# A change to a kernel

A Trainium2 kernel in raw Bass. Each change is traced through the code before it is run; then its result is given, and at the end why.

## The inputs

The reference program's inputs, by name, type and shape:

~~~text
x: float32 [2, 512, 128]
cond_1024: float32 [2, 128]
mask_BxSxSx11_ik0: int32 [2, 512, 512, 11]
L0_cond_W_self: float32 [128, 256]
L0_cond_b_self: float32 [128]
L0_cond_w_bias: float32 [11]
L0_cond_b_bias: float32 []
L0_cond_Wq: float32 [2, 128, 128]
L0_cond_bq: float32 [2, 128]
L0_cond_Wk: float32 [2, 128, 128]
L0_cond_bk: float32 [2, 128]
L0_cond_Wout: float32 [2, 16, 8, 128]
L0_cond_bout: float32 [2, 128]
L1_cond_W_ada: float32 [128, 768]
L1_cond_b_ada: float32 [768]
L1_cond_scale1: float32 [128]
L1_cond_W_qkv: float32 [128, 384]
L1_cond_b_qkv: float32 [384]
L1_cond_W_out: float32 [128, 128]
L1_cond_b_out: float32 [128]
L1_cond_scale2: float32 [128]
L1_cond_W_ff1: float32 [128, 512]
L1_cond_b_ff1: float32 [512]
L1_cond_W_ff2: float32 [512, 128]
L1_cond_b_ff2: float32 [128]
L2_cond_Wm: float32 [128, 768]
L2_cond_bm: float32 [768]
L2_cond_Lam_re: float32 [32]
L2_cond_Lam_im: float32 [32]
L2_cond_B_re: float32 [32, 128]
L2_cond_B_im: float32 [32, 128]
L2_cond_C_re: float32 [128, 32]
L2_cond_C_im: float32 [128, 32]
L2_cond_D_diag: float32 [128]
L2_cond_log_step: float32 [32]
L2_cond_Wc: float32 [128, 256]
L2_cond_bc: float32 [256]
L2_cond_W1: float32 [128, 512]
L2_cond_b1: float32 [512]
L2_cond_W2: float32 [512, 128]
L2_cond_b2: float32 [128]
L3_cond_g1: float32 [128]
L3_cond_g2: float32 [128]
L3_cond_w_qkv: float32 [128, 384]
L3_cond_b_qkv: float32 [384]
L3_cond_w_ao: float32 [128, 128]
L3_cond_b_ao: float32 [128]
L3_cond_w_fc: float32 [128, 1024]
L3_cond_b_fc: float32 [1024]
L3_cond_w_fo: float32 [512, 128]
L3_cond_b_fo: float32 [128]
L3_cond_w_t1: float32 [128, 256]
L3_cond_b_t1: float32 [256]
L3_cond_w_t2: float32 [128, 512]
L3_cond_b_t2: float32 [512]
~~~

## The kernel

This version passes the check below. Parts that the changes do not touch are left out, as marked.

~~~python
from contextlib import ExitStack
import concourse.bass as bass
from concourse import mybir
F32 = mybir.dt.float32
BF16 = mybir.dt.bfloat16
I32 = mybir.dt.int32
ALU = mybir.AluOpType
ACT = mybir.ActivationFunctionType
X_AXIS = mybir.AxisListType.X
P = 128
B, T, D = 2, 512, 128
NB = T // P
NT = B * NB
L, M0 = 11, 20
H0, H1, H3 = 16, 8, 16
# ... lines 16 to 19 left out
D1 = D // H1
D3 = D // H3
PAD = 32
G3 = 4
NG3 = H3 // G3
NIT = B * NG3
UNITS = 2 * NIT
NROW = 9 * D3
AUG = 96
NEG = -9000000000000000.0
ROUND = 1.5 * 2.0 ** 23
ROUND12 = 1.5 * 2.0 ** 11
TWO_PI = 6.283185307179586
TURN = (6.28125, 0.0019350051879882812, 3.0199159819e-07)
W0 = dict(ident=P, wsv=P, wsq=P, wq=2 * P, wk=2 * P, wo=2 * P, kmask0=H0, vmask0=NC0 * H0,
          bself=1, bq0=2, bk0=2, bout0=2, cond=2, steps_hi=T // 16, steps_lo=16,
# ... lines 36 to 42 stand in the diff
ROWS = dict(wbias0=L, bbias0=1, rgate=4 * P, rqkv1=3 * P, rout1=P, rff2_1=P, rff2_2=P, rqkv3=3 * P,
            rao=P, rfo=P)
def build_program(nc, w0, wm, w1, w2, w3, rows, xt_in, adj_in, out, q_scr, k_scr):
    with ExitStack() as ctx:
        sems = {}
        def sem(name):
            if name not in sems:
                sems[name] = ctx.enter_context(nc.semaphore(name))
            return sems[name]
        def sb(name, shape, dt=F32):
            return ctx.enter_context(nc.sbuf_tensor(name, shape, dt))
        def arena(name, words):
            return [sb(name, [P, words]), 0]
        def carve(a, shape, dt=F32):
            n = 1
            for k in shape[1:]:
                n *= k
            words = n if dt in (F32, I32) else n // 2
            v = a[0][0:shape[0], a[1]:a[1] + words]
            a[1] += words
            if dt is not F32:
                v = v.bitcast(dt)
            names = "abcd"[:len(shape) - 1]
            if len(names) > 1:
                v = v.rearrange(f"p ({' '.join(names)}) -> p {' '.join(names)}",
                                **{c: k for c, k in zip(names, shape[1:])})
            return v
        packed = {}
        tiles = {}
        for tag, spec in (("w0", W0), ("wm", WM), ("w1", W1), ("w2", W2), ("w3", W3), ("rw", ROWS)):
            n = sum(spec.values())
            tiles[tag] = sb(tag + "_sb", [P, n])
            at = 0
            for name, width in spec.items():
                packed[name] = tiles[tag][:, at:at + width]
                at += width
        def W(name):
            return packed[name]
        ident = W("ident")
        attn = arena("attn", 23 * 1024)
# ... lines 83 to 127 left out
        bres = sb("bres", [P, 3, B, P])
        X = sb("X", [P, NT, P])
        Xb = sb("Xb", [P, NT, P])
        st = sb("st", [P, NT, 6])
        mv = sb("mv", [P, NT, 2])
        msq = sb("msq", [P, NT])
        var = sb("var", [P, NT])
        rstd = sb("rstd", [P, NT])
        mhalf = sb("mhalf", [P, NT])
        xn = sb("xn", [P, NT, P])
        early[1] = 0
        qk = carve(early, [P, NT, 2 * P])
        hT = carve(early, [P, B * T])
# ... lines 141 to 149 stand in the diff
        otok = carve(attn, [P, NT, P])
        mx1 = sb("mx1", [P, 2, H1])
        rc1 = sb("rc1", [P, 2, H1])
        attn[1] = 0
        v3 = carve(attn, [P, NIT, NB, G3, PAD])
        qa = [carve(attn, [P, G3, T], BF16) for j in range(2)]
        ka = [carve(attn, [P, G3, T], BF16) for j in range(2)]
        split = carve(attn, [P, 2 * B, 3, T], BF16)
        res3 = carve(attn, [P, 2 * B, T])
        tail = attn[1]
        p3 = carve(attn, [P, 2, 2, NB, T])
        o3 = carve(attn, [P, NB, NIT, G3 * D3])
        mlp[1] = 0
        vg = [carve(mlp, [P, NB, G3, PAD]) for j in range(2)]
# ... lines 164 to 171 left out
        attn[1] = tail
        rt1 = carve(attn, [P, NT, 2 * P])
        rt2 = carve(attn, [P, NT, 2 * P])
# ... lines 175 to 180 left out
        uw2 = carve(attn, [P, T])
        xs = carve(attn, [P, T])
        bbar = carve(attn, [P, P])
        bbT = carve(attn, [P, P])
        cga = carve(attn, [P, B, P])
        cgb = carve(attn, [P, B, P])
        dg = carve(attn, [P, B, P])
        attn[1] = tail
        sg3 = carve(attn, [P, 2, T])
        PP = [ctx.enter_context(nc.psum_tensor(f"pp{j}", [P, 2, 512], F32)) for j in range(4)]
        def bank(k):
            return PP[k // 2][:, k % 2, :]
        block = ctx.enter_context(nc.Block())
# ... lines 194 to 199 stand in the diff
            return slice(b * T, (b + 1) * T)
        def btiles(b):
            return slice(b * NB, (b + 1) * NB)
        @block.sync
        def _(sp):
            sp.dma_start(tiles["w0"][:, :], w0).then_inc(sem("ld_w0"), 16)
            sp.dma_start(adj[0][:, :], adj_in[0]).then_inc(sem("ld_adj0"), 16)
            sp.dma_start(tiles["wm"][:, :], wm).then_inc(sem("ld_wm"), 16)
            sp.dma_start(tiles["w2"][:, :], w2).then_inc(sem("ld_w2"), 16)
            sp.dma_start(tiles["w3"][:, :], w3).then_inc(sem("ld_w3"), 16)
            def store(b):
                for part in range(3):
                    for n, scr, places in ((2 * b, q_scr, (part,)), (2 * b + 1, k_scr, (part, part + 3))):
# ... lines 213 to 217 left out
            def load(u, par, hp):
                step_q = q_scr.rearrange("n i (d c) t -> (n i d) (c t)", c=G3)
                step_k = k_scr.rearrange("n i (d c) t -> (n i d) (c t)", c=G3)
                half_row = slice(hp * 2 * T, (hp + 1) * 2 * T)
                heads = slice(2 * hp, 2 * hp + 2)
# ... lines 223 to 226 left out
                sp.dma_start(qa[par][0:NROW, heads, :].rearrange("p c t -> p (c t)"),
                             qs.unsqueeze(0).to_broadcast([3, 3 * D3, 2 * T])).then_inc(sem(f"ld_q{par}{hp}"), 16)
# ... lines 229 to 248 left out
            with sp.Fori(0, NIT // 2 - 1) as pair:
                for j in range(4):
                    slot(pair * 4 + j, pair * 2 + j // 2, j // 2, j % 2)
            maxima(UNITS - 2, 1, 0)
            maxima(UNITS - 1, 1, 1)
            for b in range(B):
                sp.wait_ge(sem("xr"), 2 * 5 + b + 1)
                sp.dma_start(out[:, b * T:(b + 1) * T], X[:, btiles(b), :].rearrange("p w f -> p (w f)"))\
# ... lines 257 to 262 left out
        def claim(eng, k, name, value):
            if k in freed:
                eng.wait_ge(sem(freed[k][0]), freed[k][1])
            freed[k] = (name, value)
        @block.tensor
        def _(eng):
            def mm(o, l, r, start=True, stop=True):
                return pe.matmul(o, l, r, start=start, stop=stop)
            def bias_rows(j, k):
                lo, hi = 512 * j, min(512 * (j + 1), sum(ROWS.values()))
                claim(eng, k, "rows", j + 1)
                mm(bank(k)[:, 0:hi - lo], ones[0:1, :], rows_in[:, lo:hi]).then_inc(sem("rows_mm"), 1)
            eng.wait_ge(sem("ld_xT"), 16)
            eng.wait_ge(sem("consts"), 1)
            for b in range(B):
                claim(eng, 6 + b, "keep", b + 1)
                mm(bank(6 + b)[0:1, :], ones[:, 0:1], xT[:, half(b)]).then_inc(sem("rowsum"), 1)
            eng.wait_ge(sem("ld_w0"), 16)
            claim(eng, 5, "qrow", 1)
            for b in range(B):
                last = mm(bank(5)[0:1, b * P:(b + 1) * P], W("cond")[:, b:b + 1], W("wsq"))
# ... lines 284 to 286 left out
            for b in range(B):
                claim(eng, b, "sfT", b + 1)
                mm(bank(b), W("wsv"), xT[:, half(b)], True, False)
                eng.wait_ge(sem("keep"), b + 1)
                eng.wait_ge(sem("qrow"), 1)
                mm(bank(b), qrow[:, b * P:(b + 1) * P], keep[:, half(b)], False, True).then_inc(sem("sf_mm"), 1)
            for b in range(B):
                eng.wait_ge(sem("sfT"), b + 1)
                for d in range(2):
                    n = 2 * b + d
                    claim(eng, 2 + n, "qhT", n + 1)
                    mm(bank(2 + n), W("wq")[:, tile_cols(d)], sfT[:, half(b)]).then_inc(sem("qh_mm"), 1)
            claim(eng, 6, "kblk", 4)
            for b in range(B):
                for d in range(2):
                    n = 2 * b + d
                    mm(bank(6)[:, 32 * n:32 * n + M0], W("wk")[:, tile_cols(d)], sfT[:, b * T:b * T + M0])\
# ... lines 304 to 306 left out
            for b in range(B):
                eng.wait_ge(sem("kvrep"), b + 1)
                for d in range(2):
                    n = 2 * b + d
                    claim(eng, 4 + n, "vblk", n + 1)
                    for c in range(NC0):
                        last = mm(bank(4 + n)[0:RC, c * P:(c + 1) * P],
                                  kvrep[b][:, HC * c:HC * c + HC, :].rearrange("p h m -> p (h m)"),
                                  W("wo")[:, tile_cols(d)])
                    last.then_inc(sem("vf_mm"), 1)
            def l0_scores(g):
                b, d, h = g // 4, (g // 2) % 2, g % 2
                pr = PP[g % 2]
                claim(eng, 2 * (g % 2), "s0_m", g + 1)
                claim(eng, 2 * (g % 2) + 1, "s0_m", g + 1)
                eng.wait_ge(sem("kblk"), 2 * b + d + 1)
                eng.wait_ge(sem("qhT"), 2 * b + d + 1)
                for t in range(2):
                    i = b * NB + 2 * h + t
                    last = mm(pr[:, t, 0:H0 * M0], qhT[d][:, tile_cols(i)],
                              kblk[2 * b + d][:, :, :].rearrange("p h m -> p (h m)"))
                last.then_inc(sem("s0_mm"), 1)
            def l0_turn(g):
                claim(eng, 4, "w0T", 2 * g + 2)
                claim(eng, 5, "w0T", 2 * g + 2)
                eng.wait_ge(sem("w0n"), g + 1)
                for t in range(2):
                    for c in range(NC0):
                        n = RC if c < 2 else RLAST
                        last = pe.transpose(PP[2][0:n, t, c * P:(c + 1) * P],
                                            w0p[:, g % 4, t, c * RC:c * RC + n], ident)
                last.then_inc(sem("w0_tr"), 1)
            def l0_out(b, d):
                k = 6 + b
                if d == 0:
                    claim(eng, k, "l0sum", b + 1)
                eng.wait_ge(sem("w0T"), 8 * b + 4 * d + 4)
                eng.wait_ge(sem("vblk"), 2 * b + d + 1)
                for c in range(NC0):
                    n = RC if c < 2 else RLAST
                    last = mm(bank(k), vblk[2 * b + d][0:n, c, :], w0T[2 * b + d][0:n, c, :],
# ... lines 348 to 350 left out
            def l0_back(b):
                claim(eng, b, "x0", b + 1)
                eng.wait_ge(sem("l0x"), b + 1)
                for w in range(NB):
                    last = pe.transpose(bank(b)[:, tile_cols(w)], xoT[:, tile_cols(b * NB + w)], ident)
# ... lines 356 to 358 left out
            claim(eng, 4, "modc", 1)
# ... lines 360 to 363 left out
            for j in range(12):
                lhs, rhs = ((W("wcol1"), silu_c[:, :]) if j < 4 else
                            (W("wcol2"), cond) if j < 10 else (W("wt1"), cond))
                at = j if j < 4 else j - 4 if j < 10 else j - 10
                last = mm(bank(4)[:, 2 * j:2 * j + 2], lhs[:, tile_cols(at)], rhs)
            last.then_inc(sem("mod_mm"), 1)
            for b in range(B):
                claim(eng, 5 + b, "gate", b + 1)
                mm(bank(5 + b)[:, 0:2 * P], bc_silu[:, b, :], W("wgate1"))
                mm(bank(5 + b)[:, 2 * P:4 * P], bc_cond[:, b, :], W("wgate2")).then_inc(sem("gate_mm"), 1)
            claim(eng, 7, "modd", 1)
            eng.wait_ge(sem("tpe"), 1)
            for j in range(4):
                last = mm(bank(7)[:, 2 * j:2 * j + 2], W("wcol3")[:, tile_cols(j)], tpe[:, :])
# ... lines 378 to 391 left out
            def l3_qkT(b):
                for j in range(2):
                    n = 2 * b + j
                    claim(eng, n, "res3", n + 1)
                    eng.wait_ge(sem("rope3"), b + 1)
                    for wt in range(NB):
                        last = pe.transpose(bank(n)[:, tile_cols(wt)], qk[:, b * NB + wt, j * P:(j + 1) * P], ident)
                    last.then_inc(sem("qkT3_mm"), 1)
            def norm_turn(n, b):
                claim(eng, 4 + b, "hT", 2 * n + b + 1)
                eng.wait_ge(sem("xn"), NT * n + NB * (b + 1))
                for w in range(NB):
                    last = pe.transpose(bank(4 + b)[:, tile_cols(w)], xn[:, b * NB + w, :], ident)
                last.then_inc(sem("norm_tr"), 1)
            def mlp_down(n, w, b):
                claim(eng, 6 + b, "xr", 2 * {0: 1, 1: 3, 2: 5}[n] + b + 1)
                eng.wait_ge(sem("gT"), 8 * n + 4 * b + 4)
                for wt in range(NB):
                    for c in range(4):
                        last = mm(bank(6 + b)[:, tile_cols(wt)], gT[:, c, tile_cols(b * NB + wt)], w(b, c),
                                  c == 0, c == 3)
                last.then_inc(sem("down_mm"), 1)
            def mlp(n, w_up, w_down):
# ... lines 415 to 417 left out
                for k in range(8):
                    b, c = k // 4, k % 4
                    if k == 0 and n == 0:
                        o_proj(0, 1, 7, wout1g[:, 1, :])
                    if k == (2 if n else 3):
                        norm_turn(m, 1)
                    if k == 6:
                        eng.wait_ge(sem("gated_w"), 4 + 2 * n)
                        mlp_down(n, w_down, 0)
                    eng.wait_ge(sem("hT"), 2 * m + b + 1)
                    claim(eng, k % 4, "gT", 8 * n + k + 1)
                    mm(bank(k % 4), w_up[:, tile_cols(c)], hT[:, half(b)]).then_inc(sem("up_mm"), 1)
                mlp_down(n, w_down, 1)
            def qkv(n, w, b):
                for i in range(b * NB, (b + 1) * NB):
                    if i % NB == 0:
# ... lines 434 to 460 stand in the diff
                claim(eng, 5, "pT1", w + 1)
                eng.wait_ge(sem("exp1"), w + 1)
                for h in range(H1):
                    last = pe.transpose(PP[2][:, h // 4, tile_cols(h % 4)], p1[:, w % 2, h, :], ident)
                last.then_inc(sem("p1_tr"), 1)
            def l1_values(w):
                claim(eng, 6, "os1", w + 1)
                eng.wait_ge(sem("pT1"), w + 1)
                eng.wait_ge(sem("vv"), w + 1)
                eng.wait_ge(sem("ones_v"), 2)
                for h in range(H1):
                    g = h % 4
                    last = mm(bank(6)[PAD * g:PAD * g + PAD, tile_cols(h // 4)], v1[:, w, h, :], pT1[:, w % 2, h, :])
                last.then_inc(sem("pv1_mm"), 1)
            def l1_tokens(w):
                claim(eng, 7, "otok1", w + 1)
                eng.wait_ge(sem("os1"), w + 1)
                for j in range(2):
                    last = pe.transpose(bank(7)[:, tile_cols(j)], os1[:, w % 2, j, :], ident)
                last.then_inc(sem("ot1_mm"), 1)
            def o_turn(n, b, k, src):
                claim(eng, k, "oT", 2 * n + b + 1)
                eng.wait_ge(sem("otok1" if n == 0 else "otok3"), (NB if n == 0 else NIT) * (b + 1))
                for wt in range(NB):
                    last = pe.transpose(bank(k)[:, tile_cols(wt)], src(wt), ident)
                last.then_inc(sem("oT_mm"), 1)
            def o_proj(n, b, k, w):
                claim(eng, k, "xr", 2 * (4 if n else 0) + b + 1)
                eng.wait_ge(sem("oT"), 2 * n + b + 1)
                for wt in range(NB):
                    last = mm(bank(k)[:, tile_cols(wt)], oT[:, tile_cols(b * NB + wt)], w)
                last.then_inc(sem("proj_mm"), 1)
            for k in range(NT + 4):
                if k < NT:
                    l1_scores(k)
                if k == 2:
                    l1_qkT(1)
                if 0 <= k - 2 < NT:
                    l1_turn(k - 2)
                if 0 <= k - 3 < NT:
                    l1_values(k - 3)
                if k == NT:
                    o_turn(0, 0, 0, lambda wt: otok[:, wt, :])
                if 0 <= k - 4 < NT:
                    l1_tokens(k - 4)
                if k == NT + 1:
                    eng.wait_ge(sem("gated_w"), 2)
                    o_proj(0, 0, 2, wout1g[:, 0, :])
            o_turn(0, 1, 1, lambda wt: otok[:, NB + wt, :])
            norm_turn(1, 0)
            mlp(0, W("wff1_1"), lambda b, c: wff2g[0][:, b, c, :])
            claim(eng, 0, "bbT", 1)
            eng.wait_ge(sem("bbar"), 1)
            pe.transpose(bank(0)[:, 0:P], bbar[:, :], ident).then_inc(sem("bbar_tr"), 1)
            eng.wait_ge(sem("bbT"), 1)
            claim(eng, 2, "rotin", 1)
            claim(eng, 3, "rotin", 2)
            for b in range(B):
                norm_turn(2, b)
                eng.wait_ge(sem("hT"), 2 * 2 + b + 1)
                for j in range(2):
                    last = mm(bank(2 + j)[64 * b:64 * b + 64, :], bbT[:, 64 * j:64 * j + 64], hT[:, half(b)])
            last.then_inc(sem("u_mm"), 1)
            eng.wait_ge(sem("cg"), 3 * B)
            for b in range(B):
                claim(eng, 6 + b, "xr", 2 * 2 + b + 1)
                for wt in range(NB):
                    mm(bank(6 + b)[:, tile_cols(wt)], hT[:, tile_cols(b * NB + wt)], dg[:, b, :], wt == 0, False)
            eng.wait_ge(sem("rotout"), 2)
            for b in range(B):
                for wt in range(NB):
                    o = bank(6 + b)[:, tile_cols(wt)]
                    mm(o, uw[:, tile_cols(wt)], cga[:, b, :], False, False)
                    last = mm(o, uw2[:, tile_cols(wt)], cgb[:, b, :], False, wt == NB - 1)
# ... lines 535 to 542 left out
            def l3_score(u, par, hp, j):
# ... lines 544 to 546 left out
                mm(bank(j % 2), qa[par][0:AUG, h, tile_cols(w)], ka[par][0:AUG, h, :]).then_inc(sem("s3_mm"), 1)
            def l3_pair(u, par, hp, s, t):
# ... lines 549 to 551 left out
                last = mm(PP[1 + s % 2][:, t, :], ka[par][:, h, tile_cols(2 * (s % 2) + t)], qa[par][:, h, :])
                if t:
                    last.then_inc(sem("st3"), 1)
            def l3_values(u, par, hp, k):
# ... lines 556 to 560 left out
                for e in range(2):
                    for h in range(2):
                        strip = PAD * (2 * e + h)
                        last = mm(bank(6)[strip:strip + PAD, hp * 2 * P:(hp + 1) * 2 * P]
# ... lines 565 to 574 left out
            def l3_tokens(u, hp):
# ... lines 576 to 580 left out
                for w in range(2):
                    last = pe.transpose(bank(7)[:, tile_cols(w)], os3[:, hp, tile_cols(w)], ident)
# ... lines 583 to 614 left out
            with eng.Fori(0, NIT // 2 - 1) as pair:
                for j in range(4):
                    u, par = pair * 4 + (2 + j), 1 - j // 2
                    l3_it["values"] = pair * 2 + (1 + j) // 2
                    l3_slot(u, par, j % 2, pair + (1 + j // 2))
            def o3_tile(b):
                return lambda wt: o3[:, wt, b * NG3:(b + 1) * NG3, :].rearrange("p g f -> p (g f)")
# ... lines 622 to 633 left out
            for k in range(8):
# ... lines 635 to 638 left out
                claim(eng, 2 * (k % 2), "gT", 16 + k + 1)
                claim(eng, 2 * (k % 2) + 1, "sg3", k + 1)
                mm(bank(2 * (k % 2) + 1), W("wfc")[:, tile_cols(4 + c)], hT[:, half(b)]).then_inc(sem("fc_mm"), 1)
                mm(bank(2 * (k % 2)), W("wfc")[:, tile_cols(c)], hT[:, half(b)]).then_inc(sem("fc_mm"), 1)
            for b in range(B):
                mlp_down(2, lambda b, c: W("wfo")[:, tile_cols(c)], b)
        @block.scalar
        def _(eng):
            eng.dma_start(xT[:, :], xt_in).then_inc(sem("ld_xT"), 16)
            eng.dma_start(rows_in, rows).then_inc(sem("ld_rows"), 16)
# ... lines 649 to 666 left out
            act.copy(qrow[:, :], bank(5)[0:1, 0:2 * P]).then_inc(sem("qrow"), 1)
            def rows_evac(j):
                lo, hi = 512 * j, min(512 * (j + 1), sum(ROWS.values()))
                eng.wait_ge(sem("rows_mm"), j + 1)
                act.copy(tiles["rw"][:, lo:hi], bank((4, 7, 0, 1)[j])[:, 0:hi - lo]).then_inc(sem("rows"), 1)
            rows_evac(0)
            for b in range(B):
                eng.wait_ge(sem("sf_mm"), b + 1)
                ident_act(sfT[:, half(b)], bank(b), W("bself")).then_inc(sem("sfT"), 1)
            for b in range(B):
                for d in range(2):
                    n = 2 * b + d
                    eng.wait_ge(sem("qh_mm"), n + 1)
                    ident_act(qhT[d][:, half(b)], bank(2 + n), W("bq0")[:, d:d + 1]).then_inc(sem("qhT"), 1)
# ... lines 681 to 683 left out
            act.copy(adj_w[1][:, :, :].rearrange("p n l -> p (n l)"), adj[1][:, :]).then_inc(sem("adj_f"), 1)
# ... lines 685 to 687 left out
            def l0_evac(g):
                b, d, h = g // 4, (g // 2) % 2, g % 2
                dst = w0T[2 * b + d]
                cols = slice(2 * h * P, 2 * h * P + 2 * P)
                pr = PP[2]
                eng.wait_ge(sem("w0_tr"), g + 1)
                act.copy(dst[:, 0:2, cols].rearrange("r c (t q) -> r t c q", t=2),
                         pr[0:RC, :, 0:2 * P].rearrange("r t (c q) -> r t c q", c=2)).then_inc(sem("w0T"), 1)
                act.copy(dst[0:RLAST, 2, cols].rearrange("r (t q) -> r t q", t=2),
                         pr[0:RLAST, :, 2 * P:3 * P]).then_inc(sem("w0T"), 1)
            def x0_evac(b):
                eng.wait_ge(sem("l0_back"), b + 1)
                act.copy(X[:, btiles(b), :].rearrange("p w f -> p (w f)"), bank(b)).then_inc(sem("x0"), 1)
# ... lines 701 to 710 left out
            def norm_evac(n, b):
                eng.wait_ge(sem("norm_tr"), 2 * n + b + 1)
                if n == 0:
                    eng.wait_ge(sem("scl"), 1)
                ident_act(hT[:, half(b)], bank(4 + b), shf[:, n, b:b + 1], scl[:, n, b:b + 1]).then_inc(sem("hT"), 1)
            def mlp_act(n, bias):
                for k in range(8):
                    b, c = k // 4, k % 4
                    if n and k == 0:
                        norm_evac(3, 0)
                    if k == (2 if n else 3):
                        norm_evac(3 if n else 1, 1)
                    eng.wait_ge(sem("up_mm"), 8 * n + k + 1)
                    act.activation(gT[:, c, half(b)], bank(k % 4), ACT.Gelu_apprx_tanh, bias=bias[:, c:c + 1])\
                       .then_inc(sem("gT"), 1)
            def oT_evac(n, b, k):
# ... lines 727 to 735 stand in the diff
            l1_qkT(0)
            for k in range(NT + 2):
                if k == 2:
                    l1_qkT(1)
                w = k
                if w < NT:
                    eng.wait_ge(sem("sub1"), w + 1)
                    act.activation(p1[:, w % 2, :, :], p1[:, w % 2, :, :], ACT.Exp, scale=float(D1) ** -0.5)\
                       .then_inc(sem("exp1"), 1)
                w = k - 1
                if 0 <= w < NT:
                    eng.wait_ge(sem("p1_tr"), w + 1)
                    if w >= 2:
                        eng.wait_ge(sem("pv1_mm"), w - 1)
                    act.copy(pT1[:, w % 2, :, :].rearrange("p h q -> p (h q)"),
                             PP[2][:, :, :].rearrange("p a q -> p (a q)")).then_inc(sem("pT1"), 1)
                w = k - 2
                if 0 <= w < NT:
# ... lines 754 to 756 left out
                    act.copy(os1[:, w % 2, :, :].rearrange("p a q -> p (a q)"), bank(6)[:, 0:2 * P])\
# ... lines 758 to 762 left out
            mlp_act(0, W("bff1_1"))
# ... lines 764 to 768 left out
            act.copy(bbT[:, :], bank(0)[:, 0:P]).then_inc(sem("bbT"), 1)
# ... lines 770 to 774 left out
            for b in range(B):
                for n in range(2 * b, 2 * b + 2):
                    eng.wait_ge(sem("qkT3_mm"), n + 1)
                    act.copy(split[:, n, 0, :], bank(n)).then_inc(sem("split1"), 1)
                for n in range(2 * b, 2 * b + 2):
                    eng.wait_ge(sem("res3"), n + 1)
                    act.copy(split[:, n, 1, :], res3[:, n, :]).then_inc(sem("split2"), 1)
            def l3_exp(u, hp, s):
# ... lines 783 to 785 left out
                act.activation(p3[:, hp, s // 2, 2 * (s % 2):2 * (s % 2) + 2, :], PP[1 + s % 2][:, :, :], ACT.Exp,
                               scale=float(D3) ** -0.5).then_inc(sem("exp3"), 1)
            def l3_mT(u, hp):
                eng.wait_ge(sem("m3_tr"), u + 1)
                act.copy(mT3[:, hp, :], bank(7)[0:3 * 2 * NB, 2 * P:2 * P + P // 2].bitcast(BF16))\
                    .then_inc(sem("mT3"), 1)
            def l3_out(u, hp):
# ... lines 793 to 795 left out
                act.copy(os3[:, hp, :], bank(6)[:, hp * 2 * P:(hp + 1) * 2 * P]).then_inc(sem("os3"), 1)
# ... lines 797 to 825 left out
        def _(eng):
            def tt(o, a, b, op):
                return pool.tensor_tensor(o, a, b, op)
# ... lines 829 to 833 left out
            pool.tensor_copy(bc_cond[:, :, :], W("cond").unsqueeze(2).to_broadcast([P, B, P])).then_inc(sem("bcast"), 1)
            eng.wait_ge(sem("silu_c"), 1)
            pool.tensor_copy(bc_silu[:, :, :], silu_c[:, :].unsqueeze(2).to_broadcast([P, B, P])).then_inc(sem("bcast"), 1)
            for b in range(B):
                eng.wait_ge(sem("sfT"), b + 1)
                pool.tensor_copy(kvrep[b][:, :, :],
                                 sfT[:, b * T:b * T + M0].unsqueeze(1).to_broadcast([P, NC0 * HC, M0]))\
                    .then_inc(sem("kvrep"), 1)
            eng.wait_ge(sem("adj_f"), 1)
            tt(adj_w[1][:, :, :], adj_w[1][:, :, :], W("wbias0").unsqueeze(1).to_broadcast([P, NT * M0, L]), ALU.mult)\
                .then_inc(sem("mprod1"), 1)
            def l0_sub(g):
                eng.wait_ge(sem("mx0"), g + 1)
                v = w0p[:, g % 4, :, :].rearrange("p t (h m) -> p (t h) m", m=M0)
                tt(v, v, mx0[:, g % 4, :].unsqueeze(2).to_broadcast([P, 2 * H0, M0]), ALU.subtract)\
                    .then_inc(sem("sub0"), 1)
            def l0_norm(g):
                eng.wait_ge(sem("rs0"), g + 1)
                v = w0p[:, g % 4, :, :].rearrange("p t (h m) -> p (t h) m", m=M0)
                tt(v, v, rs0[:, g % 4, :].unsqueeze(2).to_broadcast([P, 2 * H0, M0]), ALU.mult)\
# ... lines 854 to 859 left out
            pool.memset(v1[:, :, :, D1:PAD], 0.0).then_inc(sem("ones_v"), 1)
            eng.wait_ge(sem("ones_v"), 1)
            pool.memset(v1[:, :, :, D1:D1 + 1], 1.0).then_inc(sem("ones_v"), 1)
            eng.wait_ge(sem("ld_w1"), 16)
            eng.wait_ge(sem("ld_w2"), 16)
            eng.wait_ge(sem("rows"), NROWS)
            eng.wait_ge(sem("gate"), B)
            def gcols(b, j, n=None):
                g = gate[:, b, j * P:(j + 1) * P]
                return g if n is None else g.unsqueeze(1).to_broadcast([P, n, P])
            for b in range(B):
                tt(wout1g[:, b, :], W("wout1"), gcols(b, 0), ALU.mult).then_inc(sem("gated_w"), 1)
            for b in range(B):
                tt(bres[:, 0, b, :], W("rout1"), gcols(b, 0), ALU.mult).then_inc(sem("gated_b"), 1)
            def residual(n, bias):
                use = {0: 0, 1: 1, 2: 3, 3: 4, 4: 5}[n]
                for b in range(B):
                    if use == 0:
                        eng.wait_ge(sem("x0"), b + 1)
                    else:
                        eng.wait_ge(sem("xr"), 2 * (use - 1) + b + 1)
                    tt(Xb[:, btiles(b), :], X[:, btiles(b), :], bias(b).unsqueeze(1).to_broadcast([P, NB, P]), ALU.add)\
                        .then_inc(sem("xb"), 1)
            def norm_pow(n):
                for b in range(B):
                    eng.wait_ge(sem("var"), 2 * n + b + 1)
                    if n == 0 and b == 0:
                        eng.wait_ge(sem("consts"), 2)
                    tt(rstd[:, btiles(b)], var[:, btiles(b)], mhalf[:, btiles(b)], ALU.pow).then_inc(sem("rstd"), 1)
            norm_pow(0)
            eng.wait_ge(sem("gated_b"), 2)
# ... lines 891 to 902 stand in the diff
            for b in range(B):
                tt(bres[:, 1, b, :], W("rff2_1"), gcols(b, 1), ALU.mult).then_inc(sem("gated_b"), 1)
            norm_pow(1)
            eng.wait_ge(sem("gated_b"), 4)
            residual(1, lambda b: bres[:, 1, b, :])
            for b in range(B):
                tt(wff2g[1][:, b, :, :], W("wff2_2").rearrange("p (c f) -> p c f", c=4), gcols(b, 3, 4), ALU.mult)\
                    .then_inc(sem("gated_w"), 1)
            for b in range(B):
                tt(bres[:, 2, b, :], W("rff2_2"), gcols(b, 3), ALU.mult).then_inc(sem("gated_b"), 1)
            pool.memset(v3[:, :, :, :, D3:PAD], 0.0).then_inc(sem("ones_v"), 1)
            eng.wait_ge(sem("ones_v"), 3)
            pool.memset(v3[:, :, :, :, D3:D3 + 1], 1.0).then_inc(sem("ones_v"), 1)
            eng.wait_ge(sem("ld_w3"), 16)
            for name, wide in (("cos3", cos3), ("sin3", sin3)):
                pool.tensor_copy(wide[:, :, :, :], W(name).rearrange("p (w c) -> p w c", w=NB).unsqueeze(2)
                                 .to_broadcast([P, NB, 2 * NG3, D3])).then_inc(sem("wide3"), 1)
# ... lines 920 to 931 left out
            pool.tensor_copy(identb[:, :], ident).then_inc(sem("identb"), 1)
# ... lines 933 to 960 left out
            with eng.Fori(1, NIT // 2) as pair:
                for j in range(2):
                    l3_split_max(pair * 4 + 2 * j, 0)
                    values(pair * 2 + j, j)
                    l3_split_max(pair * 4 + (2 * j + 1), 1)
# ... lines 966 to 968 left out
        def _(eng):
            def tt(o, a, b, op):
                return dve.tensor_tensor(o, a, b, op)
# ... lines 972 to 1012 left out
            def ssm_inputs():
# ... lines 1014 to 1032 left out
                for b in range(B):
# ... lines 1034 to 1036 left out
                    stt(dg[:, b, :], ident, W("dcol"), g, ALU.mult, ALU.mult).then_inc(sem("cg"), 1)
            def l0_blocks():
                tt(bout_sum[:, :], W("bout0")[:, 0:1], W("bout0")[:, 1:2], ALU.add).then_inc(sem("bout_sum"), 1)
                eng.wait_ge(sem("kh_mm"), 4)
                for n in range(4):
                    d = n % 2
                    dve.scalar_tensor_tensor(
                        out=kblk[n][:, :, :], in0=bank(6)[:, 32 * n:32 * n + M0].unsqueeze(1).to_broadcast([P, H0, M0]),
                        scalar=W("bk0")[:, d:d + 1], in1=W("kmask0").unsqueeze(2).to_broadcast([P, H0, M0]),
                        op0=ALU.add, op1=ALU.mult).then_inc(sem("kblk"), 1)
            def l0_value_blocks():
                for n in range(4):
                    eng.wait_ge(sem("vf_mm"), n + 1)
                    tt(vblk[n][:, :, :].rearrange("r c (h e) -> r (c h) e", h=H0),
                       bank(4 + n)[0:RC, 0:NC0 * P].rearrange("r (k e) -> r k e", e=P // H0),
                       W("vmask0")[0:RC, :].unsqueeze(2).to_broadcast([RC, NC0 * H0, P // H0]), ALU.mult)\
                        .then_inc(sem("vblk"), 1)
            def l0_tiles(src, g):
                b, d, h = g // 4, (g // 2) % 2, g % 2
                i = b * NB + 2 * h
                return src[:, d, i * M0:(i + 2) * M0].rearrange("p (t m) -> p t m", t=2).unsqueeze(2)\
                    .to_broadcast([P, 2, H0, M0])
            def flat(g):
                return w0p[:, g % 4, :, :].rearrange("p t (h m) -> p (t h) m", m=M0)
            def l0_bias(g):
# ... lines 1062 to 1065 left out
                tt(w0p[:, g % 4, :, :].rearrange("p t (h m) -> p t h m", m=M0),
                   PP[g % 2][:, :, 0:H0 * M0].rearrange("p t (h m) -> p t h m", m=M0),
# ... lines 1068 to 1076 left out
            def l0_final(b):
# ... lines 1078 to 1080 left out
                dve.scalar_tensor_tensor(out=l0sum[:, b, :], in0=bank(k), scalar=bout_sum[:, :], in1=sfT[:, half(b)],
                                         op0=ALU.add, op1=ALU.add).then_inc(sem("l0sum"), 1)
                eng.wait_ge(sem("l0sum"), b + 1)
                dve.scalar_tensor_tensor(out=xoT[:, half(b)], in0=l0sum[:, b, :], scalar=0.0, in1=xT[:, half(b)],
# ... lines 1085 to 1088 left out
            for b in range(B):
                ssm_angles(b)
                eng.wait_ge(sem("rowsum"), b + 1)
                dve.tensor_scalar(keep[:, half(b)], bank(6 + b)[0:1, :], 0.0, None, ALU.not_equal)\
# ... lines 1093 to 1099 left out
            for d in range(2):
                if d == 0:
                    eng.wait_ge(sem("rows"), 1)
                    tt(adj_w[0][:, :, :], adj[0][:, :].rearrange("p (n l) -> p n l", l=L),
                       W("wbias0").unsqueeze(1).to_broadcast([P, NT * M0, L]), ALU.mult).then_inc(sem("mprod0"), 1)
# ... lines 1105 to 1121 left out
            def modulation():
                eng.wait_ge(sem("mod_mm"), 1)
                eng.wait_ge(sem("rows"), NROWS)
                tt(modc[:, :, :], bank(4)[:, 0:24].rearrange("p (j b) -> p j b", b=B),
                   W("bmod").unsqueeze(2).to_broadcast([P, 12, B]), ALU.add).then_inc(sem("modc"), 1)
# ... lines 1127 to 1133 left out
                tt(modd[:, :, :], bank(7)[:, 0:8].rearrange("p (j b) -> p j b", b=B),
                   W("bmodd").unsqueeze(2).to_broadcast([P, 4, B]), ALU.add).then_inc(sem("modd"), 1)
# ... lines 1136 to 1164 left out
            def norm_stats(n, b, centred):
# ... lines 1166 to 1177 left out
                bt = btiles(b)
# ... lines 1179 to 1198 left out
            def add_residual(u, done, k, b):
                base = X if u == 2 else Xb
                eng.wait_ge(sem(done[0]), done[1] + b + 1)
# ... lines 1202 to 1205 left out
                tt(X[:, btiles(b), :].rearrange("p w f -> p (w f)"), bank(k),
                   base[:, btiles(b), :].rearrange("p w f -> p (w f)"), ALU.add).then_inc(sem("xr"), 1)
            def residual_norm(u, done, k, centred, together=False):
                add_residual(u, done, k, 0)
                norm_stats(u + 1, 0, centred)
                if together:
                    add_residual(u, done, k + 1, 1)
                norm_apply(u + 1, 0, centred)
                if not together:
                    add_residual(u, done, k + 1, 1)
                norm_stats(u + 1, 1, centred)
                norm_apply(u + 1, 1, centred)
            def l1_qkv(b):
                for i in range(b * NB, (b + 1) * NB):
                    eng.wait_ge(sem("qkv_mm"), i + 1)
# ... lines 1221 to 1227 stand in the diff
                r2 = rt2[:, btiles(b), :].rearrange("p w (h c) -> p (w h) c", c=D1)
                n, hd = NB * 2 * H1, D1 // 2
                tt(r1, v, W("cos1").unsqueeze(1).to_broadcast([P, n, D1]), ALU.mult).then_inc(sem("rope_t"), 1)
                tt(r2[:, :, 0:hd], v[:, :, hd:D1], W("sin1")[:, 0:hd].unsqueeze(1).to_broadcast([P, n, hd]), ALU.mult)\
# ... lines 1232 to 1248 stand in the diff
                    eng.wait_ge(sem("s1_mm"), w + 1)
                    s = PP[w % 2][:, :, :].rearrange("p a (h k) -> p (a h) k", k=P)
                    dve.tensor_reduce(mx1[:, w % 2, :], s, X_AXIS, ALU.max).then_inc(sem("mx1"), 1)
                    eng.wait_ge(sem("mx1"), w + 1)
                    if w >= 2:
# ... lines 1254 to 1259 stand in the diff
                if 0 <= w < NT:
                    eng.wait_ge(sem("ot1_mm"), w + 1)
                    o = bank(7)[:, 0:2 * P].rearrange("p (h c) -> p h c", c=PAD)
                    dve.reciprocal(rc1[:, w % 2, :], o[:, :, D1]).then_inc(sem("rc1"), 1)
                    eng.wait_ge(sem("rc1"), w + 1)
                    tt(otok[:, w, :].rearrange("p (h c) -> p h c", c=D1), o[:, :, 0:D1],
                       rc1[:, w % 2, :].unsqueeze(2).to_broadcast([P, H1, D1]), ALU.mult).then_inc(sem("otok1"), 1)
                if k == NT + 1:
                    add_residual(0, ("proj_mm", 0), 2, 0)
                if k == NT + 2:
                    norm_stats(1, 0, False)
                if k == NT + 3:
                    norm_apply(1, 0, False)
# ... lines 1273 to 1285 left out
            dve.tensor_tensor_scan(xs[:, :], col[:, 2:3].to_broadcast([P, T]), uw[:, :], 0.0, ALU.mult, ALU.add)\
# ... lines 1287 to 1291 left out
            def l3_qkv(b, tiles=range(NB)):
                for w in tiles:
                    i = b * NB + w
                    eng.wait_ge(sem("qkv_mm"), NT + i + 1)
                    tt(qk[:, i, :], bank(qkv_bank(i))[:, 0:2 * P], W("rqkv3")[:, 0:2 * P], ALU.add).then_inc(sem("qk"), 1)
                    tt(v3[:, btiles(b), w, :, 0:D3],
# ... lines 1298 to 1300 left out
            def l3_rope(b):
                eng.wait_ge(sem("qk"), NT + NB * (b + 1))
                eng.wait_ge(sem("wide3"), 2)
                v = qk[:, btiles(b), :].rearrange("p w (r c) -> p (w r) c", c=G3)
                r1 = rt1[:, btiles(b), :].rearrange("p w (r c) -> p (w r) c", c=G3)
                r2 = rt2[:, btiles(b), :].rearrange("p w (r c) -> p (w r) c", c=G3)
                n = NB * 2 * NG3 * D3
                cos, sin = (t[:, :, :, :].rearrange("p w g c -> p (w g c)") for t in (cos3, sin3))
                tt(r1, v, cos.unsqueeze(2).to_broadcast([P, n, G3]), ALU.mult).then_inc(sem("rope_t3"), 1)
                for e in range(2):
                    tt(r2[:, e:n:2, :], v[:, 1 - e:n:2, :], sin[:, e:n:2].unsqueeze(2).to_broadcast([P, n // 2, G3]),
                       ALU.mult).then_inc(sem("rope_t3"), 1)
                eng.wait_ge(sem("rope_t3"), 3 * (b + 1))
                tt(v, r1, r2, ALU.add).then_inc(sem("rope3"), 1)
# ... lines 1315 to 1339 left out
            def l3_tokens(u):
# ... lines 1341 to 1344 left out
                tt(o3[:, :, :, :].rearrange("p w i f -> p w (i f)")[:, :, bass.ds(u * (2 * D3), 2 * D3)]
                   .rearrange("p w (h c) -> p w h c", h=2),
                   o[:, :, :, 0:D3], rc3[:, :, :].unsqueeze(3).to_broadcast([P, NB, 2, D3]), ALU.mult)\
# ... lines 1348 to 1373 left out
            for k in range(8):
# ... lines 1375 to 1379 left out
                dve.scalar_tensor_tensor(out=gT[:, c, half(b)], in0=bank(2 * (k % 2)), scalar=W("bfc")[:, c:c + 1],
# ... lines 1381 to 1394 left out
def _rope_angles(n, dim):
    import numpy as np
    inv = np.float32(1.0) / np.float32(10000.0) ** (np.arange(0, dim, 2, dtype=np.float32) / np.float32(dim))
    return np.arange(n, dtype=np.float32)[:, None] * inv[None, :].astype(np.float32)
def _layout(inp):
# ... lines 1400 to 1409 left out
    p = np.arange(P)
    z["ident"] = np.eye(P)
    ws = f["L0_cond_W_self"]
    z["wsv"], z["wsq"] = ws[:, :D].T, ws[:, D:].T
    z["wq"] = f["L0_cond_Wq"].transpose(2, 0, 1)
    z["wk"] = f["L0_cond_Wk"].transpose(2, 0, 1)
    z["wo"] = f["L0_cond_Wout"].reshape(2, P, D).transpose(2, 0, 1)
    z["kmask0"] = (p[:, None] // 8 == np.arange(H0)) * np.float32(1 / np.sqrt(8))
    r = np.arange(RC)
    z["vmask0"] = np.stack([HC * c + r[:, None] // M0 == np.arange(H0) for c in range(NC0)], 1)
    z["bself"] = rows_to_cols(f["L0_cond_b_self"])
    z["bq0"], z["bk0"], z["bout0"] = f["L0_cond_bq"].T, f["L0_cond_bk"].T, f["L0_cond_bout"].T
    z["cond"] = f["cond_1024"].T
    ada, bada = f["L1_cond_W_ada"], f["L1_cond_b_ada"]
    wm, bm = f["L2_cond_Wm"], f["L2_cond_bm"]
    wc, bc = f["L2_cond_Wc"], f["L2_cond_bc"]
    z["wcol1"], z["wgate1"] = chunks(ada, (0, 1, 3, 4)), chunks(ada, (2, 5))
# ... lines 1427 to 1433 stand in the diff
    z["bff1_1"] = rows_to_cols(f["L1_cond_b_ff1"])
    z["bmod"] = np.concatenate([rows_to_cols(bada, (0, 1, 3, 4)), rows_to_cols(bm, (0, 1, 3, 4)),
                                rows_to_cols(bc), rows_to_cols(f["L3_cond_b_t1"])], 1)
    z["bmodd"] = rows_to_cols(f["L3_cond_b_t2"])
    z["s1a"], z["s1b"] = rows_to_cols(f["L1_cond_scale1"]), rows_to_cols(f["L1_cond_scale2"])
    z["g3a"], z["g3b"] = rows_to_cols(f["L3_cond_g1"]), rows_to_cols(f["L3_cond_g2"])
    z["wcol2"] = np.concatenate([chunks(wm, (0, 1, 3, 4)), wc], 1)
    z["wgate2"] = chunks(wm, (2, 5))
    z["wff1_2"], z["wff2_2"] = f["L2_cond_W1"], stacked(f["L2_cond_W2"])
    bre, bim, cre, cim = (f["L2_cond_" + n] for n in ("B_re", "B_im", "C_re", "C_im"))
    z["bx"] = np.concatenate([bre, bim, bim, bre])
    z["by"] = np.concatenate([bim, bre, bre, bim])
    z["cta"] = np.concatenate([cre.T, cim.T] * 2)
    z["ctb"] = np.concatenate([cim.T, cre.T] * 2)
    z["steps_hi"] = np.tile(16 * np.arange(T // 16), (P, 1))
    z["steps_lo"] = np.tile(np.arange(16), (P, 1))
# ... lines 1450 to 1455 left out
    own = (p[:, None] // 64 == np.arange(B)[None, :])
# ... lines 1457 to 1461 left out
    hd, g, c = np.meshgrid(np.arange(D3), np.arange(NG3), np.arange(G3), indexing="ij")
# ... lines 1463 to 1465 left out
    order = np.concatenate([perm, P + perm, 2 * P + np.arange(P)])
# ... lines 1467 to 1469 left out
    sign = np.where(np.arange(D3) % 2 == 0, -1.0, 1.0)
# ... lines 1471 to 1481 left out
    return {
        "w0": _pack(W0, z), "wm": _pack(WM, z), "w1": _pack(W1, z), "w2": _pack(W2, z), "w3": _pack(W3, z),
        "rows": np.concatenate([z[n].reshape(1, -1) for n in ROWS], 1).astype(np.float32),
# ... lines 1485 to 1487 left out
def kernel(**inputs):
# ... lines 1489 to 1493 left out
    args = [nc.dram_tensor(n, arrays[n].shape, mybir.dt.from_np(arrays[n].dtype), kind="ExternalInput").ap()
            for n in ("w0", "wm", "w1", "w2", "w3", "rows", "xt", "adj")]
# ... lines 1496 to 1502 left out
~~~

## The check

Each version is built for the chip and then run in the instruction-level simulator with its race detector on. The run must end, and the outputs must be finite and agree with the reference within bounds. A version can fail by a data race, a semaphore race, a deadlock, NaN or inf, wrong values, a read of memory that it has not written, or a refusal by the build. The simulator fills memory that was never written with NaN and refuses most reads of bytes that still belong to an earlier tile. The race detector takes semaphore waits and drains, with what follows from them, as order. Queue order serves between TensorE's matmuls and transposes, except in the row-tile case below; on another engine it does not order a compute instruction's write after an earlier compute instruction's read, whatever the distance. It also counts as data races, when nothing orders them, two engines on one PSUM bank and 32-partition quadrant, reads included; two matmuls from different row tiles of one tiling mode into one bank and quadrant; and two Pool instructions in which different Q7 cores both read or both write the same 16 partitions, the cores being counted from each operand's start partition. A wait on an engine's compute instruction covers its earlier compute instructions. Most reads of SBUF or PSUM bytes last written under another tensor's name are refused, padding included.

## Change 1, to the kernel above

~~~diff
--- before.py
+++ after.py
@@ -36,7 +36,7 @@
           lam_re=1, lam_im=1, log_step=1, sa=1, sb=1, sign1=2, sign2=2, dcol=1, halfpi=1)
 WM = dict(wcol1=4 * P, wgate1=2 * P, wcol2=6 * P, wgate2=2 * P, wt1=2 * P, wcol3=4 * P,
           bmod=12, bmodd=4, s1a=1, s1b=1, g3a=1, g3b=1)
-W1 = dict(wqkv1=3 * P, wout1=P, wff1_1=4 * P, wff2_1=4 * P, kmask1=H1, cos1=D1, sin1=D1, bff1_1=4)
+W1 = dict(wqkv1=3 * P, wout1=P, wff1_1=4 * P, wff2_1=4 * P, cos1=D1, sin1=D1, bff1_1=4)
 W2 = dict(wff1_2=4 * P, wff2_2=4 * P, bx=P, by=P, cta=P, ctb=P, bff1_2=4)
 W3 = dict(wqkv3=3 * P, wao=P, wfc=8 * P, wfo=4 * P, cos3=NB * D3, sin3=NB * D3, bfc=8)
 NROWS = 4
@@ -141,9 +141,8 @@
         oT = carve(early, [P, B * T])
         attn[1] = 0
         v1 = carve(attn, [P, NT, H1, PAD])
-        qT1 = carve(attn, [P, B * T])
-        kT1 = carve(attn, [P, B * T])
-        kb1 = carve(attn, [P, 2, H1, P])
+        qT1 = [carve(attn, [P, B * T]) for odd in range(2)]
+        kT1 = [carve(attn, [P, B * T]) for odd in range(2)]
         p1 = carve(attn, [P, 2, H1, P])
         pT1 = carve(attn, [P, 2, H1, P])
         os1 = carve(attn, [P, 2, 2, P])
@@ -194,6 +193,8 @@
         pe, dve, act, pool = nc.tensor, nc.vector, nc.scalar, nc.gpsimd
         def qkv_bank(i):
             return (6 + i) % 8
+        def l1_qkT_bank(b, n):
+            return (6, 7, 4 * b, 4 * b + 1)[n]
         def tile_cols(i):
             return slice(i * P, (i + 1) * P)
         def half(b):
@@ -434,27 +435,30 @@
                         norm_turn(4 if n else 0, b)
                     if n == 0 and i == 0:
                         l0_back(1)
-                    if i == 6:
+                    if i == (6 if n else 6):
                         (l3_qkT if n else l1_qkT)(0)
                     claim(eng, qkv_bank(i), "vv", NT * n + i + 1)
                     eng.wait_ge(sem("hT"), 2 * (4 if n else 0) + b + 1)
                     mm(bank(qkv_bank(i))[:, 0:3 * P], hT[:, tile_cols(i)], w).then_inc(sem("qkv_mm"), 1)
             def l1_qkT(b):
                 eng.wait_ge(sem("rope"), b + 1)
-                for j in range(2):
-                    claim(eng, 6 + j, "qkT1", 2 * b + j + 1)
+                for n in range(4):
+                    k, at = l1_qkT_bank(b, n), (n // 2) * P + (n % 2) * D1
+                    rows = P - (n % 2) * D1
+                    claim(eng, k, "qkT1", 4 * b + n + 1)
                     for wt in range(NB):
-                        last = pe.transpose(bank(6 + j)[:, tile_cols(wt)], qk[:, b * NB + wt, j * P:(j + 1) * P], ident)
+                        last = pe.transpose(bank(k)[0:rows, tile_cols(wt)], qk[:, b * NB + wt, at:at + rows], ident)
                     last.then_inc(sem("qkT_mm"), 1)
             for b in range(B):
                 qkv(0, W("wqkv1"), b)
             def l1_scores(w):
                 claim(eng, 2 * (w % 2), "sub1", w + 1)
                 claim(eng, 2 * (w % 2) + 1, "sub1", w + 1)
-                eng.wait_ge(sem("kb1"), w + 1)
-                for j in range(2):
-                    last = mm(PP[w % 2][:, j, :], qT1[:, tile_cols(w)],
-                              kb1[:, w % 2, 4 * j:4 * j + 4, :].rearrange("p h k -> p (h k)"))
+                eng.wait_ge(sem("qkT1"), 4 * (w // NB + 1))
+                for h in range(H1):
+                    rows = slice(2 * D1 * (h // 2), 2 * D1 * (h // 2) + D1)
+                    last = mm(PP[w % 2][:, h // 4, tile_cols(h % 4)], qT1[h % 2][rows, tile_cols(w)],
+                              kT1[h % 2][rows, tile_cols(w)])
                 last.then_inc(sem("s1_mm"), 1)
             def l1_turn(w):
                 claim(eng, 4, "pT1", w + 1)
@@ -727,9 +731,11 @@
                 eng.wait_ge(sem("oT_mm"), 2 * n + b + 1)
                 act.copy(oT[:, half(b)], bank(k)).then_inc(sem("oT"), 1)
             def l1_qkT(b):
-                for j, dst in enumerate((qT1, kT1)):
-                    eng.wait_ge(sem("qkT_mm"), 2 * b + j + 1)
-                    act.copy(dst[:, half(b)], bank(6 + j)).then_inc(sem("qkT1"), 1)
+                for n in range(4):
+                    rows = P - (n % 2) * D1
+                    eng.wait_ge(sem("qkT_mm"), 4 * b + n + 1)
+                    act.copy((qT1, kT1)[n // 2][n % 2][0:rows, half(b)], bank(l1_qkT_bank(b, n))[0:rows, :])\
+                       .then_inc(sem("qkT1"), 1)
             norm_evac(0, 0)
             x0_evac(1)
             norm_evac(0, 1)
@@ -891,12 +897,6 @@
             residual(0, lambda b: bres[:, 0, b, :])
             tt(steps[:, :].rearrange("p (a c) -> p a c", c=16), W("steps_hi").unsqueeze(2).to_broadcast([P, T // 16, 16]),
                W("steps_lo").unsqueeze(1).to_broadcast([P, T // 16, 16]), ALU.add).then_inc(sem("steps"), 1)
-            for w in range(NT):
-                eng.wait_ge(sem("qkT1"), 2 * (w // NB + 1))
-                if w >= 2:
-                    eng.wait_ge(sem("s1_mm"), w - 1)
-                tt(kb1[:, w % 2, :, :], kT1[:, tile_cols(w)].unsqueeze(1).to_broadcast([P, H1, P]),
-                   W("kmask1").unsqueeze(2).to_broadcast([P, H1, P]), ALU.mult).then_inc(sem("kb1"), 1)
             for b in range(B):
                 tt(wff2g[0][:, b, :, :], W("wff2_1").rearrange("p (c f) -> p c f", c=4), gcols(b, 1, 4), ALU.mult)\
                     .then_inc(sem("gated_w"), 1)
@@ -1221,7 +1221,7 @@
                     tt(qk[:, i, :], bank(qkv_bank(i))[:, 0:2 * P], W("rqkv1")[:, 0:2 * P], ALU.add).then_inc(sem("qk"), 1)
                     tt(v1[:, i, :, 0:D1], bank(qkv_bank(i))[:, 2 * P:3 * P].rearrange("p (h c) -> p h c", h=H1),
                        W("rqkv1")[:, 2 * P:3 * P].rearrange("p (h c) -> p h c", h=H1), ALU.add).then_inc(sem("vv"), 1)
-            def l1_rope(b):
+            def l1_rope_products(b):
                 eng.wait_ge(sem("qk"), NB * (b + 1))
                 v = qk[:, btiles(b), :].rearrange("p w (h c) -> p (w h) c", c=D1)
                 r1 = rt1[:, btiles(b), :].rearrange("p w (h c) -> p (w h) c", c=D1)
@@ -1232,17 +1232,19 @@
                     .then_inc(sem("rope_t"), 1)
                 tt(r2[:, :, hd:D1], v[:, :, 0:hd], W("sin1")[:, hd:D1].unsqueeze(1).to_broadcast([P, n, hd]), ALU.mult)\
                     .then_inc(sem("rope_t"), 1)
+            def l1_rope_sum(b):
                 eng.wait_ge(sem("rope_t"), 3 * (b + 1))
-                tt(v, r1, r2, ALU.add).then_inc(sem("rope"), 1)
+                tt(qk[:, btiles(b), :], rt1[:, btiles(b), :], rt2[:, btiles(b), :], ALU.add).then_inc(sem("rope"), 1)
             norm_stats(0, 0, False)
             norm_apply(0, 0, False)
             l0_final(1)
             norm_stats(0, 1, False)
             l1_qkv(0)
             norm_apply(0, 1, False)
-            l1_rope(0)
+            l1_rope_products(0)
+            l1_rope_sum(0)
             l1_qkv(1)
-            l1_rope(1)
+            l1_rope_products(1)
             for k in range(NT + 4):
                 w = k
                 if w < NT:
@@ -1254,6 +1256,8 @@
                         eng.wait_ge(sem("p1_tr"), w - 1)
                     tt(p1[:, w % 2, :, :], s, mx1[:, w % 2, :].unsqueeze(2).to_broadcast([P, H1, P]), ALU.subtract)\
                         .then_inc(sem("sub1"), 1)
+                if k == 0:
+                    l1_rope_sum(1)
                 if 2 <= k < 7:
                     ssm_angles(k)
                 w = k - 4
@@ -1427,7 +1431,6 @@
     z["wt1"] = f["L3_cond_w_t1"]
     z["wqkv1"], z["wout1"], z["wff1_1"] = f["L1_cond_W_qkv"], f["L1_cond_W_out"], f["L1_cond_W_ff1"]
     z["wff2_1"] = stacked(f["L1_cond_W_ff2"])
-    z["kmask1"] = p[:, None] // D1 == np.arange(H1)
     ang = _rope_angles(P, D1)
     z["cos1"] = np.repeat(np.cos(ang), 2, 1)
     z["sin1"] = np.repeat(np.sin(ang), 2, 1) * np.where(np.arange(D1) < D1 // 2, -1.0, 1.0)
~~~

### Trace

1. Hunks in order.
- W1 loses `kmask1` (8 columns), and the host line that fills it goes too.
- `qT1`, `kT1` become lists of two [128, 1024] tiles; `kb1` goes.
- New `l1_qkT_bank`: banks 6, 7, 0, 1 for b=0 and 6, 7, 4, 5 for b=1.
- `i == (6 if n else 6)` is the same test as before.
- PE `l1_qkT`: four transpose groups per b; `qkT_mm` and `qkT1` now count to 8.
- `l1_scores`: eight 16-row matmuls per tile, operands starting at partitions 0, 32, 64, 96.
- ACT `l1_qkT`: four copies per b.
- Pool loses the `kb1` loop.
- DVE rope is split in two, and the sum for b=1 moves behind `sub1` of tile 0.

2. Space in `attn`. `kb1` was 2·8·128 = 2048 words per partition. The second `qT1` and `kT1` add 1024 each, 2048 in all. The offsets of `p1` and later tiles are unchanged. This closes.

3. Which rows does each transpose give? With D1 = 128/8 = 16: n=0 has at=0, rows=128; n=1 has at=16, rows=112; n=2 has at=128; n=3 has at=144, rows=112, ending at column 256. In the odd copy head 1 sits at row 0, head 3 at 32, head 7 at 96 to 111. The score slice for h=7 is `2 * D1 * 3` = 96 to 112, which matches; for h=6 the even copy holds columns 96 to 111 of the q block. Rows 112 to 127 of the odd copies are never written, and the highest read stops at 111. Each output partition starts at 0. This closes on `rows = slice(2 * D1 * (h // 2), ...)`.

4. Does removing the mask alter the values? Old: a 128-row product against K masked to one head by 0 or 1. New: a 16-row product of the same head. The scale remains in the Exp, `scale=float(D1) ** -0.5`. Equal sums. Pool's removed waits guarded only its own reads and writes of `kb1`, and the printed readers of `kb1` are gone.

5. The b=0 pass. PE at i=6 calls `l1_qkT(0)` after `qkv_mm` for tiles 0 to 5. The claims on banks 6, 7, 0, 1 wait for `vv` 1, 2, 3, 4. DVE does `l1_qkv(0)`, products and sum for b=0 before `l1_qkv(1)`, so `rope` reaches 1 without tiles 6 and 7. ACT copies n=0..3, and `qkT1` reaches 4. `l1_scores(0)` claims banks 0 and 1 on `qkT1` 3 and 4, and waits `qkT1 >= 4`. This closes.

6. The split rope. The sum for b=1 waits `rope_t >= 6`, three from each products call. It runs at k=0 after `sub1` of tile 0, which needs only `s1_mm` 1, and scores(0) needs only `qkT1` 4. So `rope` reaches 2. Its write of `qk` tiles 4 to 7 follows the product reads through that wait. This closes.

7. `l1_scores(0)` by hand, PP[0], banks 0 and 1:
- h=0: rows 0 to 15, bank 0 columns 0 to 127.
- h=1: rows 0 to 15 of the odd copy, bank 0 columns 128 to 255.
- h=2: rows 32 to 47, bank 0 columns 256 to 383.
- h=3: rows 32 to 47 of the odd copy, bank 0 columns 384 to 511.
- h=4, 5: rows 64 to 79, bank 1.
- h=6, 7: rows 96 to 111, bank 1.
The contraction is 16 rows and the operand start picks the row group, so heads 0 and 1 use row tile 0 and heads 2 and 3 row tile 32, both across 128 output partitions.

8. Does anything order h=1 before h=2? The lines are `for h in range(H1): ... last = mm(PP[w % 2][:, h // 4, tile_cols(h % 4)], ...)` and only then `last.then_inc(sem("s1_mm"), 1)`. No wait lies between the matmuls. Queue order does not serve across row tiles. The Trainium skill (PSUM page) states that TensorE writes from different row tiles of one tiling mode into one bank and quadrant collide, and that software must separate them. Disjoint columns do not help, since the unit is bank and quadrant. Bank 0 takes row tiles 0 and 32 in all four quadrants; bank 1 takes 64 and 96. The conflict exists on every schedule, first at tile 0. The old code used the full 128-row contraction for these scores.

9. The b=1 pass. At PE k=2: `l1_scores(2)`, `l1_qkT(1)`, `l1_turn(0)`. `l1_qkT(1)` claims banks 6, 7 on `qkT1` 1, 2 and banks 4, 5 on `vv` 7, 8, then records `freed[4] = ("qkT1", 7)` and `freed[5] = ("qkT1", 8)`. `l1_turn(0)` opens with `claim(eng, 4, "pT1", w + 1)`, so PE waits for `qkT1 >= 7`.

10. Can ACT supply 7? ACT at k=0 does exp of tile 0. At k=1 it does exp of tile 1, then `w = k - 1` = 0 and `eng.wait_ge(sem("p1_tr"), w + 1)`. `p1_tr` 1 comes from `l1_turn(0)`. ACT's `l1_qkT(1)` comes only at k=2. PE thus waits on ACT's later copies while ACT waits on PE's turn: a cycle. Before, the b=1 transposes used only banks 6 and 7, so `l1_turn(0)` did not need them. This is a second certain fault.

11. Remaining places. `l1_values(0)` claims bank 6 on `qkT1` 5 and `l1_tokens(0)` bank 7 on `qkT1` 6; these would follow. Dropping `kmask1` removes the same entry from the dictionary and from the host fill, so packing stays consistent.

12. Ranking. Two faults hold on every schedule. The row-tile conflict arises in `l1_scores(0)`, which runs to completion of its eight matmuls before PE reaches k=2. The cycle of step 10 stops the program only afterwards, at `l1_turn(0)`. With the race detector on during the run, the unordered writes into bank 0 by heads 1 and 2 should be met first; the hang is the alternative if the run's stop is reported ahead of the race. The forecast is a data race in PSUM.

Verdict before the run: it fails with a data race (chance of passing: 2 in 100).

### Result

The version failed with a data race.

~~~text
PsumBankConflict: PSUM bank conflict (core 0): PE WRITE(pp0) and the earlier PE WRITE(pp0) both use PSUM bank 0, partitions 0-31, and nothing orders them: the earlier instruction is PE instruction #170 and engine PE is only synchronized with PE instructions through #166. PSUM collision: two Tensor Engine matmuls from different row tiles (stationary operands at SBUF partitions 0 and 32, tiling mode 32x128) write the same PSUM bank quadrant (partitions 0-127 and 0-127) without ordering. The PE array runs different row tiles of one tiling mode concurrently; on trn2 this is NRT error 1004 (PSUM_COLLISION) at 4 or more fp32 columns per matmul and silently wrong sums at 1-2 columns.
Prior Instruction I-511 :  PE Matmult out=[dt.float32@pp0_set+128:[[1024, 128], [1, 128]]] in=[dt.float32@attn_set+5120:[[23552, 16], [1, 128]], dt.float32@attn_set+3072:[[23552, 16], [1, 128]]] start_tensor_calc=True stop_tensor_calc=True tile_size=(32, 128) tile_position=(0, 0) 
Current Instruction I-512 :  PE Matmult out=[dt.float32@pp0_set+256:[[1024, 128], [1, 128]]] in=[dt.float32@attn_set+757760:[[23552, 16], [1, 128]], dt.float32@attn_set+755712:[[23552, 16], [1, 128]]] start_tensor_calc=True stop_tensor_calc=True tile_size=(32, 128) tile_position=(32, 0) 
~~~

## Trying a fix

Step 8: I-511 is head 1 (row tile 0, column 128), I-512 head 2 (row tile 32, column 256), both in bank 0. One PE wait after heads 0, 1, 4, 5 separates both banks' row tiles. Step 10's cycle needs ACT's `l1_qkT(1)` before its `p1_tr` wait.

~~~diff
--- before.py
+++ after.py
@@ -456,5 +456,8 @@
                 claim(eng, 2 * (w % 2) + 1, "sub1", w + 1)
                 eng.wait_ge(sem("qkT1"), 4 * (w // NB + 1))
-                for h in range(H1):
+                for i, h in enumerate((0, 1, 4, 5, 2, 3, 6, 7)):
+                    if i == 4:
+                        last.then_inc(sem("s1_half"), 1)
+                        eng.wait_ge(sem("s1_half"), w + 1)
                     rows = slice(2 * D1 * (h // 2), 2 * D1 * (h // 2) + D1)
                     last = mm(PP[w % 2][:, h // 4, tile_cols(h % 4)], qT1[h % 2][rows, tile_cols(w)],
@@ -742,5 +745,5 @@
             l1_qkT(0)
             for k in range(NT + 2):
-                if k == 2:
+                if k == 1:
                     l1_qkT(1)
                 w = k
~~~

Before the wait each bank takes one row tile, and afterwards the other; the wait on head 5 covers heads 0, 1 and 4. ACT at k=1 needs only PE's transposes, which need `rope` 2 and `sub1` 1, so `qkT1` reaches 8 before `p1_tr` is awaited. The remaining risk is Pool's `wff2g[0]` write, now earlier, over bytes whose layout is left out; `x0` 2 still precedes it. A pass is likely. Chance of passing: 85 in 100.

The patched version passed the check.

In this run the race detector finds no race and the program ends; no chip ran it. The wait cures the collision, and heads 2, 3, 6 and 7 lose their overlap with the first four. ACT's move was not tested alone. "need `rope` 2 and `sub1` 1" is short: the claims in `l1_qkT(1)` also await `qkT1` 1, 2 and `vv` 7, 8. The remark on `wff2g[0]`'s layout rested on left-out lines.

## Why change 1 failed

The rule, from the check and the PSUM page of the Trainium skill: different row tiles of one tiling mode must not write one bank and quadrant unordered, and queue order is no order there. The original kernel's full 128-row contraction against the masked `kb1` had no such row tiles. The fault is real on the chip too: the page gives error 1004 from 4 fp32 columns, and these matmuls write 128.

The trace in hindsight. The forecast was right, and step 8 decided it. Its pair of heads is the one in the message.

No run tested the cycle of steps 9 and 10: the failing version stopped before it, and the patched version does not have it. The code supports it: `l1_turn(0)` needs `qkT1` 7 and 8, while ACT waits for `p1_tr` 1 before its second `l1_qkT`. In the patched version ACT makes those copies at k=1, ahead of that wait.

To carry over. When a full-height matmul is split into short contractions at partitions 0, 32, 64 and 96, list the row tile, the PSUM bank and the quadrants that each writes. Writes from two row tiles of one tiling mode need different banks, different quadrants of one bank, or a semaphore wait or drain between them, since TensorE queue order does not serve there.
